# A change to a kernel

A Trainium2 kernel in raw Bass. Each change is traced through the code before it is run; then its result is given, and at the end why.

## The inputs

The reference program's inputs, by name, type and shape:

~~~text
L0_attn_x: float32 [8, 512, 128]
L0_attn_w_qkv: float32 [128, 384]
L0_attn_w_out: float32 [128, 128]
L0_ffn_router_w: float32 [7, 128]
L0_ffn_w_gate: float32 [7, 128, 512]
L0_ffn_w_up: float32 [7, 128, 512]
L0_ffn_w_down: float32 [7, 512, 128]
L0_ffn_sw_gate: float32 [1, 128, 512]
L0_ffn_sw_up: float32 [1, 128, 512]
L0_ffn_sw_down: float32 [1, 512, 128]
L1_attn_W_qkv: float32 [384, 128]
L1_attn_W_out: float32 [128, 128]
L1_ffn_gate_W: float32 [128, 8]
L1_ffn_gate_b: float32 [8]
L1_ffn_W1: float32 [8, 128, 256]
L1_ffn_b1: float32 [8, 256]
L1_ffn_W2: float32 [8, 256, 128]
L1_ffn_b2: float32 [8, 128]
L1_ffn_ln_gamma: float32 [128]
L1_ffn_ln_beta: float32 [128]
~~~

## The kernel

This version passes the check below. Parts that the changes do not touch are left out, as marked.

~~~python
from contextlib import ExitStack
import concourse.bass as bass
from concourse import mybir
F32 = mybir.dt.float32
BF16 = mybir.dt.bfloat16
U32 = mybir.dt.uint32
I32 = mybir.dt.int32
ALU = mybir.AluOpType
ACT = mybir.ActivationFunctionType
AX = mybir.AxisListType
P = 128
D = 128
S = 512
B = 8
NT = S // P
H = 16
DH = D // H
HG = 4
NG = H // HG
# ... lines 20 to 26 stand in the diff
KC = 10
EPS = 1e-5
def attention(nc, X, const, w, scratch, causal, due=None):
    L = "c" if causal else "w"
    KINDS = 1 if causal else 3
    U = 8 if causal else 12
    R = U // HG
    SMU = HG * NT
    MROWS = KINDS * HG * SPLIT
    CUT = 2 if causal else 4
    AHEAD = SMU * (U - CUT) // U
    NE = 2 * HG
    VC = 0 if causal else KC
    with nc.cleanup_on_exit(), ExitStack() as ctx:
        def sb(name, shape, dt=F32):
            return ctx.enter_context(nc.sbuf_tensor(L + name, shape, dt))
        def sem(name):
            return nc.alloc_semaphore(name=L + name)
        QS = sb("qs", [P, H, S], BF16)
        KS = sb("ks", [P, H, S], BF16)
        ML = sb("ml", [SPLIT, 2, 2 * HG, S], BF16)
        E = sb("e", [P, NE, 2 * S])
        V = sb("v", [P, NT, H, 2 * VC + VW])
        VP = V if causal else sb("vp", [P, DIL, H, VW])
        VS = sb("vs", [P, 2, NT, D])
# ... lines 52 to 55 left out
        xnT = sb("xnT", [P, S])
        QK = sb("qk", [P, 2, S])
        QR = sb("qr", [P, 2, S])
        PT = sb("pt", [P, 2, SPLIT, S], BF16)
        TQ = sb("tq", [P, 2, S])
        M = sb("m", [P, HG, NT, NT * DIL])
        MD = sb("md", [P, HG, NT, NT * DIL])
        NM = sb("nm", [P, KINDS * HG, NT])
        NR = sb("nr", [P, KINDS * HG, NT])
        MT = sb("mt", [P, NT, MROWS], BF16)
        MR = sb("mr", [MROWS, S], BF16)
        OS = sb("os", [P, 2, S])
        JUNK = sb("junk", [P, 4, S], BF16) if causal else None
        RL = sb("rl", [P, NT, KINDS * HG, 1])
        PR = sb("pr", [P, NT, KINDS * HG, DH])
        ON = sb("on", [P, NT, D])
        OT = sb("ot", [P, S])
        ST = ctx.enter_context(nc.psum_tensor(L + "st", [P, 2, 2 * S], F32))
# ... lines 74 to 80 stand in the diff
        s_pow = sem("pow")
        s_pj = sem("pj")
        s_vs = sem("vs")
        s_rope = sem("rope")
        s_xt = sem("xt")
# ... lines 86 to 89 left out
        s_vc = sem("vc")
        s_sm = sem("sm")
        s_mx = sem("mx")
# ... lines 93 to 99 stand in the diff
        s_tri = sem("tri")
        s_pv = sem("pv")
        s_ev = sem("ev")
        s_no = sem("no")
# ... lines 104 to 110 stand in the diff
        if due:
            s_yg = [sem(f"yg{i}") for i in range(2)]
        sdram, mdram = scratch
        SLOTS = B * NG
        def slot(n):
# ... lines 116 to 118 left out
            early = [round(i * AHEAD / (U - CUT)) for i in range(U - CUT + 1)]
            at = {}
            def put(i, name, which, *args):
                if 0 <= which < (B if name in SEQ else SLOTS):
                    at.setdefault(i, []).append((name, which, *args))
            put(1, "pv", n - 1, R - 1)
            put(5, "pv", n, 0)
            if causal:
                put(2, "evac", n - 1)
                put(3, "sel", n - 1)
                put(CUT - 1, "maxima", n + 1)
                put(CUT + 1, "rows", n + 1)
                if g == 0:
                    if b == 0:
                        put(0, "norm_stats", 1)
# ... lines 134 to 172 left out
            else:
# ... lines 174 to 191 left out
                if g == 1:
                    put(0, "proj", b + 1, 1)
                    put(0, "parts_out", b + 1, 0)
                    put(1, "part1", b + 1, 1)
                    put(2, "left1", b + 1, 1)
                    put(8, "part2", b + 1, 1)
                    put(8, "left2", b + 1, 1)
                    put(7, "parts_out", b + 1, 1)
                    put(half, "vcopy", b, 3)
                if g == 2:
                    put(0, "stacks", b + 1, 0)
                    put(0, "stacks", b + 1, 1)
                    put(1, "values", b + 1, 0)
                    put(9, "values", b + 1, 1)
                if g == 3:
                    put(0, "stacks", b + 1, 2)
                    put(0, "vcopy", b + 1, 0)
                    put(0, "vcopy", b + 1, 1)
            ev = at.get(-1, [])
            for i in range(U):
                ev.append(("scores", n, i))
                if i < CUT and n + 1 < SLOTS:
                    ev += [("smax", n + 1, AHEAD + j) for j in range(late[i], late[i + 1])]
                if i >= CUT and n + 2 < SLOTS:
# ... lines 216 to 225 stand in the diff
                order += [("rot", 0, side), ("join", 0, side)]
            order += [("part1", 0, side), ("left1", 0, side), ("part2", 0, side), ("left2", 0, side), ("parts_out", 0, side)]
        order += [("stacks", 0, 0), ("stacks", 0, 1), ("stacks", 0, 2), ("values", 0, 0)]
        if not causal:
            order.append(("values", 0, 1))
        order += [("vcopy", 0, 0), ("vcopy", 0, 1)]
        if due:
            order.append(("early", 1))
        order += [("smax", 0, j) for j in range(SMU)]
        order += [("maxima", 0), ("rows", 0)]
        order += [("smax", 1, j) for j in range(AHEAD)]
        order.append(("ready", 0))
        for n in range(SLOTS):
# ... lines 239 to 244 stand in the diff
                "xT": lambda: (s_xt, n + 1),
                "proj": lambda: (s_rope, 4 * n + 2 * more[0] + 1) if causal else (s_pj, 2 * n + more[0] + 1),
                "rot": lambda: (s_rope, 4 * n + 2 * more[0] + 2),
                "values": lambda: (s_vs, NV * n + more[0] + 1),
                "rows": lambda: (s_mr, n + 1),
                "sel": lambda: (s_no, NNO * n + 2),
                "heads_T": lambda: (s_ot, n + 1),
                "out_proj": lambda: (s_res, n + 1),
            }[name]()
        def walk(eng, handlers):
            turn = -1
            for e in order:
# ... lines 257 to 265 stand in the diff
        def window(x, t):
            n = P // DIL
            return x.rearrange("p (f i) -> p f i", f=DIL)[:, :, t * n:(t + 1) * n]
# ... lines 269 to 275 left out
        def _(pe):
            def xT(b, turn):
                pe.wait_ge(s_ln, 2 * b + 2)
                for t in range(NT):
                    m = pe.transpose(MI[:, t * P:(t + 1) * P], xn[:, t, :], const["ident"])
# ... lines 281 to 295 stand in the diff
                if j == 0:
                    pe.wait_ge(s_rd[g], 32 * b + 32)
                if n or j >= 2:
                    pe.wait_ge(s_mx, SMU * n + j - 1)
                keys = (t + 1) * P if causal else S
                pe.matmul(SM[:, j % 2, 0:keys], QS[0:MR0, h, t * P:(t + 1) * P], KS[0:MR0, h, 0:keys], start=True,
                          stop=True, skip_group_check=True).then_inc(s_sm, 1)
            def rows(n, g, b, turn):
                pe.wait_ge(s_ms, 4 * n + 4)
                out = MI[0:MROWS, 0:S // 2].bitcast(BF16)
                for t in range(NT):
                    m = pe.transpose(out[:, t * P:(t + 1) * P], MT[:, t, :], const["ident_b"])
                m.then_inc(s_full, 1)
            def scores(n, g, b, turn, i):
# ... lines 310 to 312 left out
                if i == 0:
                    pe.wait_ge(s_ml, 16 * MRD * (n + 1))
                if n or i >= 2:
                    pe.wait_ge(s_ex, U * n + i - 1)
# ... lines 317 to 323 stand in the diff
                        at = kind * S
                        pe.matmul(st[:, at:at + S], const["ones_b"][0:SPLIT, :], ML[:, g % 2, kind * HG + hs, :],
                                  start=True, stop=False, skip_group_check=True)
                        for t in range(NT):
                            q, k, out = QS[0:MR0, h, :], KS[0:MR0, h, :], st[:, at:at + S]
                            if kind == 0:
                                q, k, out = window(q, t), k[:, t * P:(t + 1) * P], window(out, t)
                            else:
                                q, k, out = q[:, t * P:(t + 1) * P], k[:, t::DIL], out[:, t * P:(t + 1) * P]
                            m = pe.matmul(out, k, q, start=False, stop=(t == NT - 1), skip_group_check=True)
# ... lines 334 to 340 stand in the diff
                pe.wait_ge(s_tri if causal else s_ex, U * n + HG * (r + 1))
                if r == 0:
                    pe.wait_ge(s_vc, n + 1)
                    if n:
                        pe.wait_ge(s_ev, n)
                if not causal and r == 0:
                    for kind in range(2):
                        for t in range(NT):
                            for hs in range(HG):
                                out = OA[VW * hs:VW * (hs + 1), :]
                                e = E[:, e_slot(g, hs), kind * S:(kind + 1) * S]
                                if kind == 0:
                                    out, e = window(out, t), window(e, t)
                                    val = V[:, t, g * HG + hs, 2 * VC:2 * VC + VW]
                                else:
                                    out, e = out[:, t * P:(t + 1) * P], e[:, t * P:(t + 1) * P]
                                    val = VP[:, t, g * HG + hs, :]
                                m = pe.matmul(out, val, e, start=(kind == 0 and t == 0), stop=False,
                                              skip_group_check=True)
                else:
                    blocks = cols(r) if causal else [(2 * (r - 1) + c, c * S, S) for c in range(2)]
                    for kb, at, width in blocks:
                        for hs in range(HG):
                            m = pe.matmul(OA[VW * hs:VW * (hs + 1), S - width:S], V[:, kb, g * HG + hs, 0:VW],
                                          E[:, e_slot(g, HG * r + hs), at:at + width],
                                          start=(causal and kb == 0), stop=(kb == NT - 1), skip_group_check=True)
                m.then_inc(s_pv, 1)
            def sel(n, g, b, turn):
                pe.wait_ge(s_ev, n + 1)
                c = KINDS * HG * OC
                for t in range(NT):
                    m = pe.matmul(MI[:, c * t:c * (t + 1)], OS[:, g % 2, t * P:(t + 1) * P], const["pick"][:, 0:c],
                                  start=True, stop=True, skip_group_check=True)
                m.then_inc(s_full, 1)
            def heads_T(b, turn):
                pe.wait_ge(s_no, NNO * NG * (b + 1))
                for t in range(NT):
                    m = pe.transpose(MI[:, t * P:(t + 1) * P], ON[:, t, :], const["ident"])
                m.then_inc(s_full, 1)
            def out_proj(b, turn):
                pe.wait_ge(s_ot, b + 1)
                for t in range(NT):
                    m = pe.matmul(MI[:, t * P:(t + 1) * P], OT[:, t * P:(t + 1) * P], w["out"], start=True, stop=True)
                m.then_inc(s_full, 1)
            walk(pe, dict(xT=xT, proj=proj, rot=rot, values=values, smax=smax, rows=rows, scores=scores, pv=pv,
                          sel=sel, heads_T=heads_T, out_proj=out_proj))
        @block.scalar
        def _(act):
# ... lines 389 to 397 stand in the diff
                act.activation(out, got, ACT.Copy).then_inc(done, 1)
            def to_phases(out, got):
                return out.rearrange("p (f i) -> p f i", f=DIL), got.rearrange("p (i f) -> p f i", f=DIL)
            def from_phases(out, got):
                return out.rearrange("p (i f) -> p f i", f=DIL), got.rearrange("p (f i) -> p f i", f=DIL)
            def proj(b, turn, side):
                if causal:
# ... lines 405 to 411 stand in the diff
                else:
                    act.wait_ge(s_pj, 2 * b + side + 1)
                if b:
                    act.wait_ge(s_pw[side], 16 * SPLIT * SPLIT * b)
                act.activation(PT[:, side, 0, :], QK[:, side, :], ACT.Copy).then_inc(s_pa[side], 1)
            def part2(b, turn, side):
                act.wait_ge(s_pt[side], NPT * b + NPT - 1)
                act.activation(PT[:, side, 1, :], QR[:, side, :], ACT.Copy).then_inc(s_pa[side], 1)
# ... lines 420 to 426 stand in the diff
                if U * n + i >= NE:
                    act.wait_ge(s_pv, R * n + r - 1)
                width = (sum(c[2] for c in cols(r)) if causal else 2 * S)
                act.activation(E[:, e_slot(g, i), 0:width], ST[:, (U * g + i) % 2, 0:width], ACT.Exp, scale=SCALE
                               ).then_inc(s_ex, 1)
            def evac(n, g, b, turn):
                act.wait_ge(s_pv, R * n + R)
                if n >= 2:
# ... lines 435 to 441 stand in the diff
            def norm_stats(b, turn):
                if due:
                    dve.wait_ge(s_yg[b % 2], 16 * 2 * NT * (b // 2 + 1))
# ... lines 445 to 450 left out
            def norm_rows(b, turn):
                dve.wait_ge(s_pow, 2 * b + 2)
                if b:
                    dve.wait_ge(s_xt, b)
                for t in range(NT):
                    m = dve.tensor_scalar(xn[:, t, :], X[:, b * NT + t, :], mv[:, t, 0:1], rstd[:, t:t + 1],
                                          ALU.subtract, ALU.mult)
                m.then_inc(s_ln, 1)
            def rotate(b, turn, side, second):
                dve.wait_ge(s_full, turn + 1)
                out = TQ[:, 0, :] if not second else TQ[:, 1, :]
                if side:
# ... lines 463 to 469 stand in the diff
                    rotate(b, turn, side, 0)
            def rot(b, turn, side):
                rotate(b, turn, side, 1)
# ... lines 473 to 479 stand in the diff
                    if SMU * n + j >= 4:
                        dve.wait_ge(s_mx, SMU * n + j - 3)
                    dve.tensor_tensor_reduce(JUNK[:, j % 4, 0:keys], SM[:, j % 2, 0:keys], const["mask_wide"][:, S - keys:S], 1.0,
# ... lines 483 to 487 left out
            def maxima(n, g, b, turn):
                dve.wait_ge(s_mx, SMU * (n + 1))
                if causal:
# ... lines 491 to 500 left out
                own = bass.AP(M, 0, [[HG * NT * step, P], [NT * step, HG], [step + 1, DIL], [DIL, NT]])
                dve.tensor_reduce(NM[:, 2 * HG:3 * HG, :], own, AX.X, ALU.max, negate=True).then_inc(s_mp, 1)
# ... lines 503 to 506 left out
                dve.wait_ge(s_mp, 4 * n + 4)
                maxima_parts(n)
# ... lines 509 to 515 stand in the diff
                        dve.tensor_copy(part[:, i], last[:, :, :]).then_inc(s_ms, 1)
                        dve.wait_ge(s_ms, 4 * n + 2 * i + 1)
                    to = NR[:, :, :] if i == 0 else part[:, SPLIT - 1]
                    if i < SPLIT - 1:
                        dve.tensor_tensor(to, last[:, :, :], part[:, i], ALU.subtract).then_inc(s_ms, 1)
                    if i == 0:
                        dve.wait_ge(s_ms, 4 * n + 2)
# ... lines 523 to 529 stand in the diff
                k = KINDS * HG
                got = MI[:, 0:NT * k * OC].rearrange("p (t k c) -> p t k c", t=NT, k=k)
                dve.reciprocal(RL[:, :, :, :], got[:, :, :, DH:OC]).then_inc(s_no, 1)
                dve.wait_ge(s_no, NNO * n + 1)
                if b:
                    dve.wait_ge(s_ot, b)
                out = ON[:, :, g * HG * DH:(g + 1) * HG * DH]
                to = out.rearrange("p t (h c) -> p t h c", h=HG) if causal else PR[:, :, :, :]
                dve.tensor_tensor(to, got[:, :, :, 0:DH], RL[:, :, :, :].broadcast_to([P, NT, k, DH]), ALU.mult
                                  ).then_inc(s_no, 1)
                if causal:
                    return
                dve.wait_ge(s_no, NNO * n + 2)
                dve.tensor_reduce(out, PR[:, :, :, :].rearrange("p t (k h) c -> p t (h c) k", k=KINDS), AX.X,
                                  ALU.add).then_inc(s_no, 1)
            def out_proj(b, turn):
# ... lines 546 to 553 stand in the diff
            def results(b, turn, t, j):
                if j:
                    pool.wait_ge(s_yg[b % 2], 16 * 2 * NT * (b // 2) + 16 * (NT + t))
                gather(b, t, j)
            def gather(b, t, j):
                at = bass.IndirectOffsetOnAxis(ap=due[0][:, j, b * NT + t:b * NT + t + 1], axis=0)
                pool.indirect_dma_start(X[:, b * NT + t, :], None, due[1], at, compute_op=ALU.add
                                        ).then_inc(s_yg[b % 2], 16)
            def early(b, turn):
# ... lines 563 to 567 left out
            if due:
                early(0, None)
            def norm_rows(b, turn):
                pool.wait_ge(s_ln, 2 * b + 1)
# ... lines 572 to 585 stand in the diff
            def left1(b, turn, side):
                pool.wait_ge(s_pa[side], 2 * b + 1)
                pool.tensor_tensor(QR[:, side, :], QK[:, side, :], PT[:, side, 0, :], ALU.subtract).then_inc(s_pt[side], 1)
            def left2(b, turn, side):
                pool.wait_ge(s_pa[side], 2 * b + 2)
                pool.tensor_tensor(PT[:, side, 2, :], QR[:, side, :], PT[:, side, 1, :], ALU.subtract).then_inc(s_pt[side], 1)
            def vcopy(b, turn, g):
                pool.wait_ge(s_vs, NV * (b + 1))
                if b:
                    pool.wait_ge(s_pv, R * (NG * (b - 1) + g + 1))
                for which, (val, c) in enumerate(layouts):
                    m = pool.tensor_copy(val[:, :, g * HG:(g + 1) * HG, c:c + DH],
                                         VS[:, which, :, g * HG * DH:(g + 1) * HG * DH].rearrange(
                                             "p t (h c) -> p t h c", h=HG))
                m.then_inc(s_vc, 1)
            def scores(n, g, b, turn, i):
                if not causal:
                    return
                pool.wait_ge(s_ex, U * n + i + 1)
                (_, at, width), (_, at2, _) = cols(i // HG)
# ... lines 606 to 621 stand in the diff
                    for c in range(SPLIT):
                        r = (a * SPLIT + c) * DH
                        sp.dma_start(sdram[side, r:r + DH].rearrange("d h n -> h d n"),
                                     PT[:, side, (a, c)[side], :]).then_inc(s_pw[side], 16)
            def stacks(b, turn, g):
                if b:
                    sp.wait_ge(s_st, U * (NG * (b - 1) + g + 1))
                for side, dst in ((0, QS), (1, KS)):
                    sp.wait_ge(s_pw[side], 16 * SPLIT * SPLIT * (b + 1))
                    sp.dma_start(dst[0:KR, g * HG:(g + 1) * HG, :], sdram[side, :, g * HG:(g + 1) * HG, :]
# ... lines 632 to 647 stand in the diff
    p = np.arange(P)
    big = np.float32(1e30)
    freqs = (1.0 / np.float32(10000.0) ** (np.arange(0, DH, 2, dtype=np.float32) / DH)).astype(np.float32)
    angle = np.outer(freqs[(p % DH) // 2], np.arange(S, dtype=np.float32)).astype(np.float32)
    pick = np.zeros((P, 3, HG, OC), np.float32)
    for k in range(3):
        for h in range(HG):
            for c in range(OC):
                pick[h * VW + KC * k + c, k, h, c] = 1.0
    parts = {
# ... lines 658 to 661 left out
        "pick": pick.reshape(P, 3 * HG * OC),
# ... lines 663 to 678 left out
    at, n = {}, 0
    for name, a in parts.items():
        at[name] = (n, n + a.shape[1])
        n += a.shape[1]
    return np.concatenate([a.astype(np.float32) for a in parts.values()], axis=1), at
def setup(nc, ctx, c_dram, at, x_dram, X, w0qkv, w0out, w1qkv, w1out):
    def sb(name, shape, dt=F32):
        return ctx.enter_context(nc.sbuf_tensor(name, shape, dt))
    C = sb("const", [P, c_dram.shape[1]])
# ... lines 688 to 693 left out
    const = {name: C[:, a:b] for name, (a, b) in at.items()}
# ... lines 695 to 697 left out
    with nc.cleanup_on_exit(), ExitStack() as inner:
# ... lines 699 to 704 left out
        def _(sp):
# ... lines 706 to 717 left out
        def _(dve):
# ... lines 719 to 726 left out
            dve.tensor_scalar(turned[:, :, 0], pairs[:, :, 1], -1.0, None, ALU.mult).then_inc(s_v, 1)
            dve.tensor_copy(turned[:, :, 1], pairs[:, :, 0]).then_inc(s_v, 1)
        @block.tensor
        def _(pe):
# ... lines 731 to 745 left out
TOP = 8
# ... lines 747 to 753 left out
IN_ROW = 2 * D + 4
Z0 = IN_ROW
MID_ROW = Z0 + D
TT = B * NT
CAP = B * S + P
UN = 4
EBITS = 3
RBITS = 9
# ... lines 762 to 764 left out
class Steps:
    def __init__(self, eng, sem):
        self.eng, self.sem, self.n = eng, sem, 0
    def wait(self):
        if self.n:
            self.eng.wait_ge(self.sem, self.n)
# ... lines 771 to 779 left out
class Routing:
    def __init__(self, nc, ctx, name, const, experts, together, blocks):
        def sb(n, shape, dt=F32):
            return ctx.enter_context(nc.sbuf_tensor(name + n, shape, dt))
        self.const, self.E, self.together, self.N = const, experts, together, blocks
# ... lines 785 to 811 left out
    def choose(self, st, dve, lo, hi):
        wide = [P, hi - lo, TOP]
        V, EQ, LOW, HOT = self.V[:, lo:hi, :], self.EQ[:, lo:hi, :], self.LOW[:, lo:hi], self.HOT[:, :, lo:hi, :]
# ... lines 815 to 853 left out
        E, N, const = self.E, self.N, self.const
# ... lines 855 to 897 left out
    def scatter(self, pool, x, rows, sem, j, tiles):
        for t in tiles:
            at = bass.IndirectOffsetOnAxis(ap=self.IDX[:, j, t:t + 1], axis=0)
            pool.indirect_dma_start(rows, at, x(t), None).then_inc(sem, 16)
def mixture0(nc, X, const, rows_dram, results_dram, SLOT, router, gate, up, down, sgate, sup, sdown):
    with nc.cleanup_on_exit(), ExitStack() as ctx:
        def sb(name, shape, dt=F32):
            return ctx.enter_context(nc.sbuf_tensor("a" + name, shape, dt))
# ... lines 906 to 915 left out
def route_and_share(nc, X, const, route, SLOT, SOURCE, weights, rows_dram, router, gate, up, down, sgate, sup, sdown):
    WG, WU, WD = weights
    with nc.cleanup_on_exit(), ExitStack() as ctx:
        def sb(name, shape, dt=F32):
            return ctx.enter_context(nc.sbuf_tensor("a" + name, shape, dt))
        def sem(name):
            return nc.alloc_semaphore(name="a" + name)
        def ps(name, shape):
            return ctx.enter_context(nc.psum_tensor("a" + name, shape, F32))
# ... lines 925 to 927 left out
        XT = sb("xT", [P, B * S])
        W12 = sb("w12", [P, 2, TT])
        PLACE = sb("place", [P, 2, TT])
        WHICH = sb("which", [P, 2, TT], U32)
# ... lines 932 to 942 left out
        G = ps("g", [P, 2, S])
        U = ps("u", [P, 2, S])
# ... lines 945 to 963 left out
        s_xt = sem("xt")
# ... lines 965 to 978 left out
        TH = TT // 2
# ... lines 980 to 1014 left out
        def walk(handlers):
            for event in events():
                if event[0] in handlers:
                    handlers[event[0]](*event[1:])
        block = ctx.enter_context(nc.Block())
        @block.vector
        def _(dve):
# ... lines 1022 to 1040 left out
            def shift_(b):
                dve.wait_ge(s_rs, 2 * b + 2)
                dve.scalar_tensor_tensor(shift[:, b % 4, :], mv[:, b % 4, :, 0], -1.0, rstd[:, b % 4, :], ALU.mult,
                                         ALU.mult).then_inc(s_sh, 1)
# ... lines 1045 to 1076 left out
            def invert(i):
                for m in range(4 * i, 4 * i + 4):
# ... lines 1079 to 1081 left out
                    dve.tensor_scalar(HB[:, m % RING, :], const["block"], BLOCK[:, j, t:t + 1], TOKEN[:, j, t:t + 1],
                                      ALU.is_equal, ALU.mult).then_inc(s_hb, 1)
            def hidden(n):
# ... lines 1085 to 1087 left out
                dve.tensor_tensor(HT[:, n % 2, :], SG[:, n % 2, :], U[:, n % 2, :], ALU.mult).then_inc(s_h, 1)
# ... lines 1089 to 1101 left out
        def _(sp):
# ... lines 1103 to 1110 left out
            def place(h):
                sp.wait_ge(s_xn, (h + 1) * B // 2)
                sp.wait_ge(s_r, marks["weighed", h])
                for j in range(2):
                    at = j * B * S + h * TH * P
# ... lines 1116 to 1121 left out
        def _(pe):
# ... lines 1123 to 1125 left out
            def turn(b):
                pe.wait_ge(s_xt0, b + 1)
                if b:
                    pe.wait_ge(s_xt, b)
# ... lines 1130 to 1132 left out
            def logits(b):
                pe.wait_ge(s_xt, b + 1)
# ... lines 1135 to 1141 left out
            def gate_(n):
# ... lines 1143 to 1145 left out
                if k == 0:
                    pe.wait_ge(s_xt, b + 1)
# ... lines 1148 to 1170 left out
        def _(act):
# ... lines 1172 to 1178 left out
            def turn(b):
                act.wait_ge(s_tp, b + 1)
                act.copy(XT[:, b * S:(b + 1) * S], TP[:, :]).then_inc(s_xt, 1)
# ... lines 1182 to 1192 left out
        def _(pool):
# ... lines 1194 to 1211 left out
def routed_pass(nc, const, table, source, weights, rows, results):
    L = "ab"
# ... lines 1214 to 1218 left out
    with nc.cleanup_on_exit(), ExitStack() as ctx:
        def sb(name, shape, dt=F32):
            return ctx.enter_context(nc.sbuf_tensor(L + name, shape, dt))
        def sem(name):
            return nc.alloc_semaphore(name=L + name)
        def ps(name, shape):
            return ctx.enter_context(nc.psum_tensor(L + name, shape, F32))
# ... lines 1226 to 1233 left out
        TH = ps("th", [P, S])
# ... lines 1235 to 1237 left out
        s_tx, s_xt, s_up, s_sg, s_h, s_th, s_ht, s_y, s_ys = (sem(n) for n in (
# ... lines 1239 to 1245 left out
        def _(sp):
            for i in range(N):
                q = i % Q
                sp.wait_ge(s_ys, i + 1)
                sp.dma_start(results[i * P:(i + 1) * P], YS[:, q, :]).then_inc(s_out[q], 16)
# ... lines 1251 to 1253 left out
        def _(pe):
            def turn_rows(i):
                pe.wait_ge(s_in[i % Q], 16 * (i // Q) + 16)
                if i:
                    pe.wait_ge(s_xt, i)
                pe.transpose(TX[:, 0:P], XB[:, i % Q, 0:D], const["ident"]).then_inc(s_tx, 1)
            turn_rows(0)
            for i in range(N + 2):
                if i % UN == 0:
                    now = word(pe, i // UN)
                if i < N:
                    pe.wait_ge(s_xt, i + 1)
# ... lines 1266 to 1293 left out
        def _(act):
            for i in range(-1, N + 1):
# ... lines 1296 to 1300 left out
                if 0 <= i + 1 < N:
# ... lines 1302 to 1305 left out
                    act.copy(XT[:, j % 2, :], TX[:, 0:P]).then_inc(s_xt, 1)
# ... lines 1307 to 1313 left out
        def _(dve):
            for i in range(N + 2):
                if i < N:
# ... lines 1317 to 1319 left out
                    dve.tensor_tensor(HH[:, i % 2, :], SG[:, i % 2, :], UP[:, i % 2, 1, 0:F], ALU.mult).then_inc(s_h, 1)
# ... lines 1321 to 1329 left out
        def _(pool):
# ... lines 1331 to 1336 left out
def mixture1(nc, X, const, rounds, out_dram, gate_w, gate_b, w1, b1, w2, b2, gamma, beta):
    with nc.cleanup_on_exit(), ExitStack() as ctx:
        def sb(name, shape, dt=F32):
            return ctx.enter_context(nc.sbuf_tensor("b" + name, shape, dt))
# ... lines 1341 to 1352 left out
def route_gate(nc, X, const, route, weights, rounds, gate_w, gate_b, w1, b1, w2, b2, gamma, beta):
    W1, W2, B1, B2, GA, BE = weights
    with nc.cleanup_on_exit(), ExitStack() as ctx:
        def sb(name, shape, dt=F32):
            return ctx.enter_context(nc.sbuf_tensor("b" + name, shape, dt))
        def sem(name):
            return nc.alloc_semaphore(name="b" + name)
        def ps(name, shape):
            return ctx.enter_context(nc.psum_tensor("b" + name, shape, F32))
# ... lines 1362 to 1397 left out
        def _(dve):
# ... lines 1399 to 1412 left out
            for b in range(B):
# ... lines 1414 to 1418 left out
                dve.scalar_tensor_tensor(shift[:, b % 3, :], mv[:, b % 3, :, 0], -1.0, rstd[:, b % 3, :], ALU.mult,
                                         ALU.mult).then_inc(s_sh, 1)
            st = Steps(dve, s_r)
            wide = [P, TT, TOP]
            V = route.V[:, :, :]
# ... lines 1424 to 1443 left out
        def _(sp):
# ... lines 1445 to 1456 left out
            for r, width in enumerate((IN_ROW, MID_ROW)):
                for e in range(NE1):
                    at = sp.value_load(route.PAD[0:1, r, e:e + 1], min_val=0, max_val=TOP * CAP - P)
                    sp.dma_start(rounds[r][bass.ds(at, P)], ZE[:, 0:width]).then_inc(s_pad, 16)
# ... lines 1461 to 1464 left out
        def _(pe):
# ... lines 1466 to 1487 left out
        def _(act):
# ... lines 1489 to 1505 left out
        def _(pool):
# ... lines 1507 to 1533 left out
def expert_pass(nc, r, const, table, weights, GA, rows, goal):
    L = f"b{r}"
    N = BLOCKS1
    Q = 16
    G = 4
# ... lines 1539 to 1541 left out
    width = MID_ROW if final else IN_ROW
    W1, W2, B1, B2 = weights
    with nc.cleanup_on_exit(), ExitStack() as ctx:
        def sb(name, shape, dt=F32):
            return ctx.enter_context(nc.sbuf_tensor(L + name, shape, dt))
        def sem(name):
            return nc.alloc_semaphore(name=L + name)
        def ps(name, shape):
            return ctx.enter_context(nc.psum_tensor(L + name, shape, F32))
        R = sb("r", [P, Q, MID_ROW])
# ... lines 1552 to 1561 left out
        TH = ps("th", [P, 2, S])
# ... lines 1563 to 1565 left out
        s_tx, s_xt, s_up, s_h, s_th, s_ht, s_y = (sem(n) for n in ("stx", "sxt", "sup", "sh", "sth", "sht", "sy"))
# ... lines 1567 to 1576 left out
        def _(sp):
            for i in range(N):
# ... lines 1579 to 1583 left out
                at = ((pair >> (RBITS * (i % 2))) & ((1 << RBITS) - 1)) * P
                sp.dma_start(R[:, q, 0:width], rows[bass.ds(at, P)]).then_inc(s_in[q], 16)
        @block.tensor
        def _(pe):
            def turn_rows(i):
                pe.wait_ge(s_in[i % Q], 16 * (i // Q) + 16)
                if i > 1:
                    pe.wait_ge(s_xt, i - 1)
                pe.transpose(TX[:, i % 2, 0:P], R[:, i % Q, 0:D], const["ident"]).then_inc(s_tx, 1)
            turn_rows(0)
            for i in range(N + 2):
                if i % UN == 0:
                    now = word(pe, i // UN)
                if i < N:
                    pe.wait_ge(s_xt, i + 1)
# ... lines 1599 to 1625 left out
        def _(act):
            for i in range(-1, N + 2 * G):
                if 0 <= i + 1 < N:
# ... lines 1629 to 1632 left out
                    act.copy(XT[:, j % 2, :], TX[:, j % 2, 0:P]).then_inc(s_xt, 1)
# ... lines 1634 to 1646 left out
        def _(dve):
            for i in range(N + 5):
# ... lines 1649 to 1661 left out
                if final and 0 <= i - 4 < N:
                    j = i - 4
                    dve.wait_ge(s_mv, j + 1)
                    dve.scalar_tensor_tensor(z0(j % Q), z0(j % Q), mv[:, j % (2 * G), 0:1], GA[:, :], ALU.subtract,
                                             ALU.mult).then_inc(s_u, 1)
# ... lines 1667 to 1672 left out
                if 0 <= i - 2 < N:
# ... lines 1674 to 1683 left out
                    else:
# ... lines 1685 to 1687 left out
                        dve.scalar_tensor_tensor(x, y, BOOST, x, ALU.mult, ALU.add).then_inc(s_bo, 1)
        @block.gpsimd
        def _(pool):
            def scatter(i):
                q = i % Q
                to = IN_TOKEN if final else IN_NEXT
                at = bass.IndirectOffsetOnAxis(ap=R[:, q, to:to + 1].bitcast(U32), axis=0)
# ... lines 1695 to 1697 left out
            def power(g):
                at = slice(g % 2 * G, (g % 2 + 1) * G)
# ... lines 1700 to 1702 left out
                pool.tensor_scalar(rstd[:, at], mv[:, at, 1], EPS, None, ALU.add).then_inc(s_rs, 1)
                pool.wait_ge(s_rs, 2 * g + 1)
                pool.tensor_tensor(rstd[:, at], rstd[:, at], const["minus_half"][:, 0:G], ALU.pow).then_inc(s_rs, 1)
# ... lines 1706 to 1724 left out
def build(nc, c, x, w0qkv, w0out, router, gate, up, down, sgate, sup, sdown, w1qkv, w1out, gate_w, gate_b, w1, b1, w2, b2,
          gamma, beta, out):
    at = constants()[1]
    with ExitStack() as ctx:
        X = ctx.enter_context(nc.sbuf_tensor("X", [P, B * NT, D], F32))
        const, attn0, attn1 = setup(nc, ctx, c, at, x, X, w0qkv, w0out, w1qkv, w1out)
# ... lines 1731 to 1735 left out
        results = nc.dram_tensor("results_0", [BLOCKS0 * P, D], F32).ap()
# ... lines 1737 to 1759 left out
~~~

## The check

Each version is built for the chip and then run in the instruction-level simulator with its race detector on. The run must end, and the outputs must be finite and agree with the reference within bounds. A version can fail by a data race, a semaphore race, a deadlock, NaN or inf, wrong values, a read of memory that it has not written, or a refusal by the build. The simulator fills memory that was never written with NaN and refuses most reads of bytes that still belong to an earlier tile. The race detector takes semaphore waits and drains, with what follows from them, as order. Queue order serves between TensorE's matmuls and transposes, except in the row-tile case below; on another engine it does not order a compute instruction's write after an earlier compute instruction's read, whatever the distance. It also counts as data races, when nothing orders them, two engines on one PSUM bank and 32-partition quadrant, reads included; two matmuls from different row tiles of one tiling mode into one bank and quadrant; and two Pool instructions in which different Q7 cores both read or both write the same 16 partitions, the cores being counted from each operand's start partition. A wait on an engine's compute instruction covers its earlier compute instructions. Most reads of SBUF or PSUM bytes last written under another tensor's name are refused, padding included.

## Change 1, to the kernel above

~~~diff
--- before.py
+++ after.py
@@ -20,7 +20,8 @@
 DIL = 4
 SPLIT = 3
 KR = SPLIT * SPLIT * DH
-MR0 = 96
+MR0 = KR
+MR1 = MR0 + SPLIT
 SCALE = float(DH) ** -0.5
 VW = 32
 OC = DH + 1
@@ -74,7 +75,7 @@
         SM = ctx.enter_context(nc.psum_tensor(L + "sm", [P, 2, S], F32))
         OA = ctx.enter_context(nc.psum_tensor(L + "oa", [P, S], F32))
         MI = ctx.enter_context(nc.psum_tensor(L + "mi", [P, S], F32))
-        s_zero = sem("zero")
+        s_ones = sem("ones")
         s_init = sem("init")
         s_ln = sem("ln")
         s_bn = sem("bn")
@@ -93,7 +94,6 @@
         s_mp = sem("mp")
         s_ms = sem("ms")
         s_mr = sem("mr")
-        s_mw = sem("mw")
         s_ml = sem("ml")
         s_st = sem("st")
         s_ex = sem("ex")
@@ -104,7 +104,7 @@
         s_ot = sem("ot")
         s_res = sem("res")
         s_full = sem("full")
-        MRD = 1 if causal else 2
+        MRD = SPLIT if causal else 2 * SPLIT
         NNO = 2 if causal else 3
         NV = 1 if causal else 2
         NPT = 3 if causal else 2
@@ -216,10 +216,11 @@
                     ev += [("smax", n + 2, j) for j in range(early[i - CUT], early[i - CUT + 1])]
                 ev += at.get(i, [])
             return ev
-        SEQ = {"results", "early", "norm_stats", "norm_rows", "xT", "proj", "rot", "join", "part1", "left1", "part2", "left2",
+        SEQ = {"ones", "fill", "results", "early", "norm_stats", "norm_rows", "xT", "proj", "rot", "join", "part1", "left1", "part2", "left2",
                "parts_out", "stacks", "values", "vcopy", "heads_T", "out_proj"}
         BANK = {"xT", "proj", "rot", "values", "rows", "sel", "heads_T", "out_proj"}
         order = [("norm_stats", 0), ("norm_rows", 0), ("xT", 0)]
+        order = [("ones", 0), ("fill", 0)] + order if causal else order + [("ones", 0), ("fill", 0)]
         for side in range(2):
             order.append(("proj", 0, side))
             if causal:
@@ -239,6 +240,13 @@
             order += slot(n)
         order += [("pv", SLOTS - 1, R - 1), ("evac", SLOTS - 1), ("sel", SLOTS - 1), ("heads_T", B - 1), ("out_proj", B - 1)]
         turns = [e for e in order if e[0] in BANK]
+        def bank(b, name, which):
+            if b:
+                return MI[:, :]
+            if name == "values" and causal:
+                return OA[:, :]
+            k = 2 * which + (name == "rot") if causal else which + 2 * (name == "values")
+            return ST[:, k // 2, (k % 2) * S:(k % 2 + 1) * S]
         def emptied(turn):
             name, n, *more = turns[turn]
             return {
@@ -257,9 +265,11 @@
                 turn += e[0] in BANK
                 if e[0] == "ready" and eng is nc.tensor:
                     eng.wait_ge(s_init, 2 * NV)
+                    eng.wait_ge(s_ones, 1)
                 if e[0] not in handlers:
                     continue
-                if e[0] in BANK and eng is nc.tensor and turn:
+                own = e[0] in ("proj", "rot", "values") and e[1] == 0
+                if e[0] in BANK and eng is nc.tensor and turn and not own:
                     eng.wait_ge(*emptied(turn - 1))
                 of = (e[1],) if e[0] in SEQ else (e[1], e[1] % NG, e[1] // NG)
                 handlers[e[0]](*of, turn, *e[2:])
@@ -281,15 +291,18 @@
                 m.then_inc(s_full, 1)
             def proj(b, turn, side):
                 pe.wait_ge(s_xt, b + 1)
-                pe.matmul(MI[:, :], w["qkv"][:, side * D:(side + 1) * D], xnT[:, :], start=True, stop=True
+                pe.matmul(bank(b, "proj", side), w["qkv"][:, side * D:(side + 1) * D], xnT[:, :], start=True, stop=True
                           ).then_inc(s_full, 1)
             def rot(b, turn, side):
-                pe.matmul(MI[:, :], w["rot"][:, side * D:(side + 1) * D], xnT[:, :], start=True, stop=True
+                pe.wait_ge(s_xt, b + 1)
+                pe.matmul(bank(b, "rot", side), w["rot"][:, side * D:(side + 1) * D], xnT[:, :], start=True, stop=True
                           ).then_inc(s_full, 1)
             def values(b, turn, which):
+                pe.wait_ge(s_xt, b + 1)
+                to = bank(b, "values", which)
                 for t in range(NT):
                     tok = xnT[:, t * P:(t + 1) * P] if which == 0 else xnT[:, t::DIL]
-                    m = pe.matmul(MI[:, t * P:(t + 1) * P], tok, w["qkv"][:, 2 * D:3 * D], start=True, stop=True)
+                    m = pe.matmul(to[:, t * P:(t + 1) * P], tok, w["qkv"][:, 2 * D:3 * D], start=True, stop=True)
                 m.then_inc(s_full, 1)
             def smax(n, g, b, turn, j):
                 h, t = g * HG + j // NT, j % NT
@@ -317,7 +330,7 @@
                 st = ST[:, u % 2, :]
                 if causal:
                     for kb, at, width in cols(i // HG):
-                        m = pe.matmul(st[:, at:at + width], KS[:, h, kb * P:(kb + 1) * P], QS[:, h, kb * P:S],
+                        m = pe.matmul(st[:, at:at + width], KS[0:MR1, h, kb * P:(kb + 1) * P], QS[0:MR1, h, kb * P:S],
                                       start=True, stop=True, skip_group_check=True)
                 elif i < HG:
                     for kind in range(2):
@@ -334,7 +347,7 @@
                 else:
                     for c in range(2):
                         kb = 2 * (i // HG - 1) + c
-                        m = pe.matmul(st[:, c * S:(c + 1) * S], KS[:, h, kb * P:(kb + 1) * P], QS[:, h, :],
+                        m = pe.matmul(st[:, c * S:(c + 1) * S], KS[0:MR1, h, kb * P:(kb + 1) * P], QS[0:MR1, h, :],
                                       start=True, stop=True)
                 m.then_inc(s_st, 1)
             def pv(n, g, b, turn, r):
@@ -389,9 +402,8 @@
             def xT(b, turn):
                 if b:
                     act.wait_ge(s_vs, NV * b)
-                lay(turn, xnT[:, :], s_xt)
-            def lay(turn, out, done, order=None):
-                got = MI[:, :]
+                lay(turn, MI[:, :], xnT[:, :], s_xt)
+            def lay(turn, got, out, done, order=None):
                 if order and not causal:
                     out, got = order(out, got)
                 act.wait_ge(s_full, turn + 1)
@@ -405,7 +417,7 @@
                     return
                 if b:
                     act.wait_ge(s_pt[side], NPT * b)
-                lay(turn, QK[:, side, :], s_pj, None if side else to_phases)
+                lay(turn, bank(b, "proj", side), QK[:, side, :], s_pj, None if side else to_phases)
             def part1(b, turn, side):
                 if causal:
                     act.wait_ge(s_pt[side], NPT * b + 1)
@@ -420,7 +432,7 @@
             def values(b, turn, which):
                 if b:
                     act.wait_ge(s_vc, NG * b)
-                lay(turn, VS[:, which, :, :].rearrange("p t d -> p (t d)"), s_vs)
+                lay(turn, bank(b, "values", which), VS[:, which, :, :].rearrange("p t d -> p (t d)"), s_vs)
             def scores(n, g, b, turn, i):
                 act.wait_ge(s_st, U * n + i + 1)
                 r = i // HG
@@ -435,7 +447,7 @@
                     act.wait_ge(s_no, NNO * (n - 1))
                 act.activation(OS[:, g % 2, :], OA[:, :], ACT.Copy).then_inc(s_ev, 1)
             def heads_T(b, turn):
-                lay(turn, OT[:, :], s_ot, from_phases)
+                lay(turn, MI[:, :], OT[:, :], s_ot, from_phases)
             walk(act, dict(xT=xT, proj=proj, part1=part1, part2=part2, values=values, scores=scores, evac=evac, heads_T=heads_T))
         @block.vector
         def _(dve):
@@ -463,7 +475,7 @@
                     dve.wait_ge(s_pt[0], NPT * b + 1)
                 elif b:
                     dve.wait_ge(s_pt[1], NPT * (b - 1) + 1)
-                dve.tensor_tensor(out, MI[:, :], const["sin"] if second else const["cos"], ALU.mult
+                dve.tensor_tensor(out, bank(b, "rot" if second else "proj", side), const["sin"] if second else const["cos"], ALU.mult
                                   ).then_inc(s_rope, 1)
             def proj(b, turn, side):
                 if causal:
@@ -473,7 +485,7 @@
             def smax(n, g, b, turn, j):
                 hs, t = j // NT, j % NT
                 dve.wait_ge(s_sm, SMU * n + j + 1)
-                if causal and j == 0 and not (isinstance(n, int) and n == 0):
+                if causal and j == 0 and n:
                     dve.wait_ge(s_ms, 4 * n)
                 if causal:
                     keys = (t + 1) * P
@@ -509,7 +521,7 @@
             def maxima_parts(n):
                 if n:
                     dve.wait_ge(s_mr, n)
-                part = MT[:, :, :].rearrange("p t (k s) -> p s k t", s=SPLIT)
+                part = MT[:, :, :].rearrange("p t (s k) -> p s k t", s=SPLIT)
                 for i in range(SPLIT):
                     last = NM if i == 0 else NR
                     if i < SPLIT - 1:
@@ -523,7 +535,7 @@
             def rows(n, g, b, turn):
                 dve.wait_ge(s_full, turn + 1)
                 if n:
-                    dve.wait_ge(s_mw, 16 * n)
+                    dve.wait_ge(s_ml, 16 * MRD * n)
                 dve.tensor_copy(MR[:, :], MI[0:MROWS, 0:S // 2].bitcast(BF16)).then_inc(s_mr, 1)
             def sel(n, g, b, turn):
                 dve.wait_ge(s_full, turn + 1)
@@ -546,8 +558,9 @@
                 dve.wait_ge(s_full, turn + 1)
                 now = X[:, bass.ds(b * NT, NT), :].rearrange("p t d -> p (t d)")
                 dve.tensor_tensor(now, now, MI[:, :], ALU.add).then_inc(s_res, 1)
-            dve.memset(QS[:, :, :], 0.0).then_inc(s_zero, 1)
-            walk(dve, dict(norm_stats=norm_stats, norm_rows=norm_rows, proj=proj, rot=rot, smax=smax, maxima=maxima,
+            def ones(b, turn):
+                dve.memset(KS[64:96, :, :], -1.0 if causal else 1.0).then_inc(s_ones, 1)
+            walk(dve, dict(ones=ones, norm_stats=norm_stats, norm_rows=norm_rows, proj=proj, rot=rot, smax=smax, maxima=maxima,
                            rows=rows, sel=sel, out_proj=out_proj))
         @block.gpsimd
         def _(pool):
@@ -572,14 +585,13 @@
                 pool.tensor_scalar(rstd[:, :], mv[:, :, 1], EPS, None, ALU.add).then_inc(s_pow, 1)
                 pool.wait_ge(s_pow, 2 * b + 1)
                 pool.tensor_tensor(rstd[:, :], rstd[:, :], const["minus_half"][:, 0:NT], ALU.pow).then_inc(s_pow, 1)
-            norm_rows(0, None)
-            pool.memset(KS[:, :, :], -1.0 if causal else 1.0).then_inc(s_zero, 1)
             layouts = ((V, 2 * VC),) if causal else ((V, 2 * VC), (VP, KC))
-            for val, _ in layouts:
-                pool.memset(val[:, :, :, :], 0.0).then_inc(s_init, 1)
-            pool.wait_ge(s_init, NV)
-            for val, c in layouts:
-                pool.memset(val[:, :, :, c + DH:c + OC], float(KINDS)).then_inc(s_init, 1)
+            def fill(b, turn):
+                for val, _ in layouts:
+                    pool.memset(val[:, :, :, :], 0.0).then_inc(s_init, 1)
+                pool.wait_ge(s_init, NV)
+                for val, c in layouts:
+                    pool.memset(val[:, :, :, c + DH:c + OC], float(KINDS)).then_inc(s_init, 1)
             def join(b, turn, side):
                 pool.wait_ge(s_rope, 4 * b + 2 * side + 2)
                 pool.tensor_tensor(QK[:, side, :], TQ[:, 0, :], TQ[:, 1, :], ALU.add).then_inc(s_pt[side], 1)
@@ -606,16 +618,13 @@
                 e = E[:, e_slot(g, i), 0:2 * at2].rearrange("p (c q) -> p c q", c=2)[:, :, 0:P]
                 pool.affine_select(e, e, [[0, 2], [1, P]], ALU.is_ge, 0.0, base=0, channel_multiplier=-1
                                    ).then_inc(s_tri, 1)
-            def later_rows(b, turn):
-                if b:
-                    norm_rows(b, turn)
-            walk(pool, dict(results=results, early=early, norm_rows=later_rows, join=join, left1=left1, left2=left2, vcopy=vcopy, scores=scores))
+            walk(pool, dict(results=results, early=early, fill=fill, norm_rows=norm_rows, join=join, left1=left1, left2=left2, vcopy=vcopy, scores=scores))
         @block.sync
         def _(sp):
-            sp.wait_ge(s_zero, 2)
+            sp.wait_ge(s_ones, 1)
             def parts_out(b, turn, side):
                 sp.wait_ge(s_pt[side], NPT * (b + 1))
-                if side == 0 and not (isinstance(b, int) and b == 0):
+                if side == 0 and b:
                     for g in range(NG):
                         sp.wait_ge(s_rd[g], 32 * b)
                 for a in range(SPLIT):
@@ -632,16 +641,15 @@
                                  ).then_inc(s_rd[g], 16)
             def rows(n, g, b, turn):
                 sp.wait_ge(s_mr, n + 1)
-                if n:
-                    sp.wait_ge(s_ml, 16 * MRD * n)
-                sp.dma_start(mdram, MR[:, :]).then_inc(s_mw, 16)
-                sp.wait_ge(s_mw, 16 * (n + 1))
                 if n >= 2:
                     sp.wait_ge(s_st, U * (n - 1))
-                rows_ = mdram.rearrange("(k s) n -> s k n", s=SPLIT)
-                sp.dma_start(QS[MR0:MR0 + SPLIT, g * HG:(g + 1) * HG, :], rows_[:, 0:HG, :]).then_inc(s_ml, 16)
-                if not causal:
-                    sp.dma_start(ML[:, g % 2, :, :], rows_[:, HG:3 * HG, :]).then_inc(s_ml, 16)
+                for i in range(SPLIT):
+                    k = KINDS * HG * i
+                    sp.dma_start(QS[MR0 + i:MR0 + i + 1, g * HG:(g + 1) * HG, :],
+                                 MR[k:k + HG, :]).then_inc(s_ml, 16)
+                    if not causal:
+                        sp.dma_start(ML[i:i + 1, g % 2, :, :],
+                                     MR[k + HG:k + 3 * HG, :]).then_inc(s_ml, 16)
             walk(sp, dict(parts_out=parts_out, stacks=stacks, rows=rows))
 def constants():
     import numpy as np
~~~

### Trace

1. The hunks in order:
 - MR0 goes 96 to KR=72, and MR1=75 is new.
 - s_zero becomes s_ones, s_mw goes, and MRD becomes 3 (causal) or 6.
 - "ones" and "fill" become events.
 - `bank()` sends batch-0 proj, rot and values to ST or OA instead of MI, and PE skips `emptied` for them.
 - PE rot and values gain an s_xt wait.
 - scores reads rows 0:75.
 - `lay` takes its source as an argument.
 - The MT column order becomes (s k), and DVE rows waits on s_ml.
 - The QS memset goes, and KS is set only on 64:96.
 - Pool norm_rows(0) moves into the walk.
 - SP rows copies MR straight into QS and ML.

2. Who writes the contracted bytes? KR = 3·3·8 = 72. stacks writes `dst[0:KR, ...]` for QS and KS. `KS[64:96]` is set to ±1 by DVE, a start at partition 64 over 32 partitions. SP starts with `sp.wait_ge(s_ones, 1)`, so the stacks write over 64..71 comes after the memset. Rows 72..74 keep ±1. QS 72..74 come from the rows DMAs. smax and the windowed kinds read 0:72, and the remaining scores read 0:75. QS 75..127 is no longer written, and no printed operand reaches it. PE sees the KS memset through `eng.wait_ge(s_ones, 1)` at "ready", which precedes every slot. This closes.

3. Does the row permutation stay consistent? MT is written through "p t (s k) -> p s k t", so its column is s·K+k with K = KINDS·HG. The transpose makes that the MR partition. SP uses `k = KINDS * HG * i`: causal reads 0:4, 4:8, 8:12; the other kind reads 0:4, 12:16, 24:28 for QS and 4:12, 16:24, 28:36 for ML. MROWS is 12 or 36, so the last row is in bounds. The old code took `rows_[:, 0:HG]` and `HG:3 * HG` for the same purposes. Part i lands in partition 72+i or ML partition i, as before up to the move. Values agree.

4. Are the new DMAs legal? The destination `QS[72+i:73+i, 4 heads, :]` is 1×4×512 and the source is 4×512: 2048 elements each. ML takes 4096 from 8×512. Ranks differ, but the untouched parts_out DMA already pairs a 16×8×512 DRAM view with a 128×512 SBUF operand. Both SBUF sides take partitions from dim 0 only, as the Trainium skill's DMA page requires, and rows run in (head, column) order on both sides. Legal on the printed evidence.

5. s_ml counting. Causal adds 3·16 = 48 per slot, the other 96. PE waits `16 * MRD * (n + 1)`: 48, 96, and for n=31 1536 causal. Could slot n+1 increments fill slot n's wait? SP issues slot n+1 only after s_mr ≥ n+2, and that DVE instruction waits `s_ml, 16 * MRD * (n+1)`, the whole of slot n. So at most one slot is in flight, and each wait is for its full total. The same wait guards MR against being overwritten while a DMA reads it. The race question ends here.

6. Overwrites of QS 72..74 and ML[g%2]. For n≥2 SP waits s_st ≥ U·(n-1), so slots through n-2 are finished. ML's previous user is n-2, and QS's is n-4. For n=0 and 1 the two ML halves are fresh. Dropping the s_mw waits removes only the guard of mdram, which is no longer touched.

7. The banks. ST is [2][1024] fp32, four 2 KiB banks; SM has two, OA one, MI one.
 - Causal: proj0→k=0, rot0→1, proj1→2, rot1→3, values→OA.
 - Other: proj 0,1→k=0,1; values 0,1→2,3.
 Each batch-0 product has its own bank, so PE writing k=1 while DVE or ACT reads k=0 is no collision. Readers call the same `bank` with the same arguments: DVE rotate with "rot" or "proj", ACT with "proj" or "values". They wait `s_full, turn + 1`; PE matmuls complete in program order per the Trainium skill's TensorE page, so running ahead does not make a count ambiguous.

8. Who protects xnT and MI once `emptied` is skipped? proj, rot and values each wait s_xt ≥ 1, which means ACT has read MI and written xnT. The next MI writer is rows(0), the next BANK event after the last values. It waits emptied(values): s_vs ≥ 1 causal, ≥ 2 otherwise. MI is free by then.

9. When scores and pv first reuse ST and OA, are the batch-0 readers done? ACT's reads (values from OA causal; proj and values from ST otherwise) precede the s_vs increment that PE awaits in rows(0), and that wait covers earlier ACT instructions. DVE's causal reads of ST precede smax(0) and rows(0) on DVE; scores(0,0) waits s_ml, fed by SP DMAs issued after s_mr, and that DVE instruction covers its earlier ones. Order exists for all four ST banks and OA. Stale has_written bits: causal pv uses start at kb=0, and ST score groups begin with start=True.

10. Startup deadlock? Causal: DVE ones, then norm_stats(0); Pool fill waits only on its own s_init, then norm_rows(0) waits s_ln 1, giving s_pow 2 for DVE norm_rows. Otherwise: norm_stats, Pool norm_rows, DVE norm_rows, then ones and fill. SP waits only on s_ones, which needs nothing from SP. Both names are in SEQ, so handlers receive (b, turn). With due, early(0) still runs ahead of the walk. No cycle.

11. Pool fill against vcopy. The zero memsets are waited on by `s_init, NV` before the constant column, and vcopy writes c:c+8, disjoint from c+8. All operands start at partition 0, so each core keeps its own partitions. "ready" waits 2·NV, matching 2 or 4 increments. Ordered.

12. Steady-state blocking: DVE rows(n) now needs slot n-1's DMAs complete, whose SP gate is s_st ≥ U·(n-2), that is scores through slot n-3. rows(n) stands in slot n-1, after PE has been given those scores. stacks(b+1,0) ahead on SP waits s_pw and, on s_st, only for slot 4b, already past at g=1 (causal) or g=2 (otherwise). PE does not wait in a circle.

13. Remaining edits: all four `lay` calls (xT, proj, values, heads_T) have the new argument order, and `if ... n` equals the old test for integer n. Lines left out could use a removed name; none printed does.

14. No fault was found. The riskiest new access is PE's first score write into ST banks that DVE and ACT read in batch 0; rows(0)'s wait on emptied(values) and the `s_ml` wait close it. The forecast is a pass, with residual doubt over builder checks on the rank-differing DMAs.

Verdict before the run: it passes the check (chance of passing: 88 in 100).

### Result

The version passed the check.

## Why change 1 passed

A near version failed with a data race:

~~~text
RaceCondition: Single-core race (core 0)
WRITE(wks) without proper synchronization with prior op WRITE(wks) which is DVE instruction #20, but this WRITE is only synchronized with DVE instructions through #19. The current op is SDMA packets on HWDGE queue of SP (qSPDynamicHW) engines 0,1,2,3,4,5,6,7,8,9,10,11 (#32 on engine 0).
Prior Instruction I-7205 : DVE Memset out=[dt.bfloat16@wks_set+524288:[[8192, 32], [1, 8192]]] mode=Const constant=16256  update:S[wones]++1
[cut]
~~~

From that version to this one:

~~~diff
--- before.py
+++ after.py
@@ -622,4 +622,5 @@
         @block.sync
         def _(sp):
+            sp.wait_ge(s_ones, 1)
             def parts_out(b, turn, side):
                 sp.wait_ge(s_pt[side], NPT * (b + 1))
~~~

The weakest place is partitions 64 to 71 of KS. `dve.memset(KS[64:96, :, :], -1.0 if causal else 1.0)` fills 32 partitions, and stacks then writes `dst[0:KR, ...]` with KR = 72, so eight partitions are written twice. `sp.wait_ge(s_ones, 1)` at the head of the SP block orders the DMA after the memset.

The near version lacks only that line. Its message names the DVE Memset on wks at +524288, which is 64·8192, with constant 16256 (bf16 1.0, the non-causal value). The other write is an SP DMA on 12 engines, and 12 is the largest divisor of 72 up to 16, which fits the stacks write.

The remaining chain does not reach the memset in the non-causal version. SP waits s_pw and s_pt, which lead through Pool and ACT to the PE transpose xT, and that waits `s_ln, 2 * b + 2`. `order + [("ones", 0), ("fill", 0)]` puts the memset after norm_rows, so the chain likely ends at DVE #19 and the memset is #20.

With causal set, ones comes first on DVE, so the later rotate waits would cover it (not run). The rule, that only waits and drains, with what follows from them, order a DMA against an earlier engine write, comes from the check's wording and the message.

On a chip. No chip run of this version is shown, and a pass in the simulator leaves that open.

The trace in hindsight. Step 2 decided it: it names the overlap at 64..71 and the `s_ones` wait that the near version lacks. It does not separate the two variants, although only the non-causal order leaves the wait as the sole protection.

Step 6 is false in "removes only the guard of mdram": the dropped DVE wait `s_mw, 16 * n` guarded MR, and `s_ml, 16 * MRD * n` replaces it, as step 5 itself uses.

The other counts hold when recomputed: 48 and 96 per slot, 1536 at n=31, MROWS 12 and 36, four ST banks. Step 14 ranks the ST reuse as riskiest; the near run shows the KS overlap failing once its wait is gone. The result settles the doubt about rank-differing DMAs for this build and simulator. Step 4 leaned on an existing DMA for that.

To carry over. When a memset is narrowed to a partition range that a DMA also partly writes, find the wait that orders them in each variant, because moving the memset in an engine's program can take it out of the reach of the indirect chain.
